# A change to a kernel

A Trainium2 kernel in Tile. Each change is traced through the code before it is run; then its result is given, and at the end why.

## The inputs

From the reference program:

~~~python
kernel_name = 'mk_adj_resnorm_d4_adj_256_8a2271'
~~~

The reference program's inputs, by name, type and shape:

~~~text
x: float32 [128, 64, 256]
adj: float32 [128, 64, 64]
nodemask: float32 [128, 64]
L0_gnn_W1: float32 [5, 256, 512]
L0_gnn_b1: float32 [5, 512]
L0_gnn_W2: float32 [5, 512, 256]
L0_gnn_b2: float32 [5, 256]
L0_gnn_fusion_w: float32 [5]
L1_gnn_W: float32 [256, 256]
L1_gnn_b: float32 [256]
L2_gnn_W: float32 [256, 256]
L2_gnn_conv_w: float32 [4]
L2_gnn_conv_b: float32 [1]
L3_gnn_weight: float32 [5, 256, 256]
L3_gnn_w_ih: float32 [768, 256]
L3_gnn_w_hh: float32 [768, 256]
L3_gnn_b_ih: float32 [768]
L3_gnn_b_hh: float32 [768]
~~~

## The kernel

This version passes the check below. Parts that the changes do not touch are left out, as marked.

~~~python
from contextlib import ExitStack, nullcontext
import numpy as np
import concourse.bass as bass
import concourse.tile as tile
from concourse import mybir
from concourse._compat import with_exitstack
F32 = mybir.dt.float32
AF = mybir.ActivationFunctionType
ALU = mybir.AluOpType
AX = mybir.AxisListType
PSUM = bass.MemoryType.PSUM
B, N, D, HID, L = 128, 64, 256, 512, 5
NG, NJ = 5, 25
GROUPS = [
    list(range(25)),
    [0, 1, 2, 3, 4, 5, 6, 7, 8],
    [0, 9, 10, 11, 12, 13, 14],
    [6, 7, 8, 12, 13, 14],
    [3, 4, 5, 9, 10, 11],
]
CB = 8
H = CB * N // 2
NCH = B // CB
NP = CB // 2
NE = 15
RUNS = [[(0, 25)], [(0, 9)], [(0, 1), (9, 6)], [(6, 3), (12, 3)], [(3, 3), (9, 3)]]
PER = [5, 14, 16, 21, 21]
TR = max(n * len(g) for n, g in zip(PER, GROUPS))
def kind(g, nb):
    return min(g, 3) + (g > 2 and nb < PER[g])
class Unit:
    def __init__(self, g, first):
        self.g, self.n = g, len(GROUPS[g])
        self.tiles = [(b, min(PER[g], B - b)) for b in range(first, min(B, first + 4 * PER[g]), PER[g])]
        self.rows = [nb * self.n for _, nb in self.tiles]
        self.off = [sum(self.rows[:t]) for t in range(len(self.tiles))]
        self.cols = sum(self.rows)
        self.b0, self.nb = first, sum(nb for _, nb in self.tiles)
        self.same, t = [], 0
        while t < len(self.tiles):
            nb = self.tiles[t][1]
            u = t + sum(m == nb for _, m in self.tiles[t:])
            self.same.append((slice(t, u), nb, nb * self.n, kind(g, nb)))
            t = u
UNITS = [Unit(g, b) for g in (1, 2, 3, 4, 0) for b in range(0, B, 4 * PER[g])]
NU = len(UNITS)
# ... lines 47 to 52 stand in the diff
    tc: tile.TileContext,
    x: bass.AP,
    adj: bass.AP,
# ... lines 56 to 75 left out
):
    nc = tc.nc
    wp = ctx.enter_context(tc.tile_pool(name="wp", bufs=1))
    small = ctx.enter_context(tc.tile_pool(name="small", bufs=4))
    keep = ctx.enter_context(tc.tile_pool(name="keep", bufs=1))
    pg = ctx.enter_context(tc.tile_pool(name="pg", bufs=5, space=PSUM))
    pt = ctx.enter_context(tc.tile_pool(name="pt", bufs=3, space=PSUM))
    dram = ctx.enter_context(tc.tile_pool(name="dram", bufs=1, space=bass.MemoryType.DRAM))
    def const(src, shape, name, eng=None, pool=wp):
        t = pool.tile(shape, F32, name=name)
        (eng or nc.sync).dma_start(t, src)
        return t
# ... lines 88 to 101 stand in the diff
        for p in range(n):
            nc.vector.bn_stats(st[:r, p, :], y[:r, p, :])
            nc.vector.bn_aggr(mv[:r, p, :], st[:r, p, :])
        ve = small.tile([128, NP], F32, name="ve")
        nc.vector.tensor_scalar(ve[:r, :n], mv[:r, :n, 1], EPS_LN, None, op0=ALU.add)
        return mv, ve
    def norm_root(mv, ve, by="v", n=NP, r=128):
        by = (by * n)[:n]
        rs = small.tile([128, NP], F32, name="rs")
        nc.gpsimd.tensor_tensor(rs[:r, :n], ve[:r, :n], mhalf[:r, :n], ALU.pow)
        nb = None
        if "a" in by:
            nb = small.tile([128, NP], F32, name="nb")
            nc.vector.scalar_tensor_tensor(nb[:r, :n], mv[:r, :n, 0], -1.0, rs[:r, :n], op0=ALU.mult, op1=ALU.mult)
        return mv, rs, nb
    def norm_apply(y, mv, rs, nb, by="v", n=NP, r=128):
        by = (by * n)[:n]
        for p in range(n):
            v = y[:r, p, :]
            if by[p] == "a":
                nc.scalar.activation(v, v, AF.Identity, bias=nb[:r, p : p + 1], scale=rs[:r, p : p + 1])
            else:
                e = nc.vector if by[p] == "v" else nc.gpsimd
                e.tensor_scalar(v, v, mv[:r, p, 0:1], rs[:r, p : p + 1], op0=ALU.subtract, op1=ALU.mult)
# ... lines 126 to 136 left out
    mhalf = wp.tile([128, NP], F32, name="mhalf")
# ... lines 138 to 141 left out
    def psum(name):
        return pt.tile([128, 512], F32, tag="pt", name=name)
# ... lines 144 to 149 left out
        aB = keep.tile([128, NP, N], F32, name="aB", bufs=1)
        ac = adj[c * CB : (c + 1) * CB].rearrange("(p two) n m -> two n p m", two=2)
        for two in range(2):
            b = slice(two * N, (two + 1) * N)
            nc.sync.dma_start(Ab[b, :, b], ac[two])
        for two in range(2):
# ... lines 156 to 162 left out
    def load_x(c):
        xt = keep.tile([128, NP, D], F32, name="xt", bufs=5)
        b = c * CB
        for two in range(2):
            for o, m, v in ((0, NJ, xa[b // XP][b % XP : b % XP + CB]), (NJ, N - NJ, xb[b : b + CB])):
                nc.sync.dma_start(
                    xt[two * N + o : two * N + o + m], v.rearrange("(p two) n d -> two n p d", two=2)[two]
                )
        xts[c] = xt
    def halves(x):
        return lambda q, k: x[:, q, k * 128 : (k + 1) * 128]
    def gather(src, m, name, pool=keep, tag="ag", bufs=1):
        a = pool.tile([128, 2, NP * 128], F32, tag=tag, name=name, bufs=bufs)
        for k in range(2):
            p = psum("pa")
            for q in range(NP):
                nc.tensor.matmul(p[:, q * 128 : (q + 1) * 128], src(q, k), m[:, q, :], start=True, stop=True)
            with tc.high_priority():
                nc.scalar.copy(a[:, k, :], p)
        return a
    adjs, xts = {}, {}
# ... lines 184 to 277 stand in the diff
        for g in gens:
            yield from g
# ... lines 280 to 282 left out
    with ExitStack() as c0:
        w0 = c0.enter_context(tc.tile_pool(name="w0", bufs=1))
        work = c0.enter_context(tc.tile_pool(name="work0", bufs=1))
        W1 = w0.tile([128, NG, 2, HID], F32, name="W1")
        W2 = w0.tile([128, NG, 4, D], F32, name="W2")
        F = w0.tile([128, 2, B, NE], F32, name="F")
        later = {}
        loads, A, AG, HG, S2, Z, XO = {}, {}, {}, {}, {}, {}, {}
        def load0(i, after=None):
# ... lines 292 to 298 stand in the diff
            for t, (b0, nb) in enumerate(u.tiles):
                row = 0
# ... lines 301 to 307 stand in the diff
                    qx.dma_start(xg[rows, t, :], x[b, f, :])
            if after == "later":
# ... lines 310 to 314 left out
        def prep(i):
# ... lines 316 to 319 left out
            AT = work.tile([TR, 4, TR], F32, name="AT", bufs=4)
            p = psum0("pT").rearrange("p (t n) -> p t n", t=4)
            scale, last = [], evictions[-1] if evictions else None
            for ts, nb, r, k in u.same:
# ... lines 324 to 333 left out
                deg = small.tile([TR, w], F32, name="deg")
# ... lines 335 to 337 left out
                for ps in parts:
# ... lines 339 to 347 left out
                    for t in range(ps.start, ps.stop):
                        nc.tensor.transpose(p[:r, t, :r], A0[:r, t, :r], ident[:r, :r])
                    d = dinv[:, ps.start - ts.start : ps.stop - ts.start, None]
                    scale.append((AT[:r, ps, :r], p[:r, ps, :r], d.to_broadcast([r, n, r])))
# ... lines 352 to 357 stand in the diff
            AT, xg = A[i]
            ag0 = work.tile([128, 2, 512], F32, name="ag0", bufs=2)
            for ks in ((0, 1),) if not i else ((0,), (1,)):
                ps = [psum0("pa0") for _ in ks]
# ... lines 362 to 375 left out
            hg = (keep if i % 2 else work).tile([128, 4, 512], F32, tag="NI", name="hg", bufs=1)
# ... lines 377 to 463 left out
            t = keep.tile([128, NP, D], F32, tag="xt", name="xo", bufs=5)
# ... lines 465 to 472 left out
        zero = keep.tile([128, 4, 512], F32, tag="NI", name="zero", bufs=1)[:, 0, :]
        nc.vector.memset(zero, 0.0)
        eye0 = w0.tile([TR, 5, NJ], F32, name="eye0")
        block0 = w0.tile([TR, 5, TR], F32, name="block0")
# ... lines 477 to 479 left out
        for _ in range(WARM):
            nc.tensor.matmul(p, zero[:, :128], zero, start=True, stop=True)
        nc.scalar.dma_start(block0[:, 1:2], c_block0[:, 1:2])
        ident = const(c_ident, [128, 128], "ident", nc.scalar)
# ... lines 484 to 487 left out
        b2c = const(b2.rearrange("g (k p) -> p (g k)", p=128), [128, NG * 2], "b2", nc.scalar, w0)
        fw = spread(fusion_w, NG, "fw", w0, nc.scalar)
        def load_first(g):
            nc.sync.dma_start(W1[:, g], w1[g].rearrange("(k p) e -> p k e", p=128))
# ... lines 492 to 497 stand in the diff
                for k in range(2):
                    nc.tensor.matmul(
                        p[:, j, :], wls[l][:, k, j * 128 : (j + 1) * 128], ih[:, q, k, :], start=k == 0, stop=k == 1
# ... lines 501 to 505 left out
        def early_stage(i, place):
            for _ in range(places.count((i - g0, place))):
                next(early)
        def stage(f, i, first=0):
            if first <= i < NU:
# ... lines 511 to 518 stand in the diff
            early_stage(i, 0)
            stage(support, i)
# ... lines 521 to 524 left out
            stage(finish, i - 1, g0)
            early_stage(i, 1)
            if i == -1:
                hidden(0)
# ... lines 529 to 535 stand in the diff
                    later[1]()
# ... lines 537 to 553 stand in the diff
                        f(o)
            if i == 0:
                with tc.issue_after(evictions[-1].ins):
                    nc.vector.memset(F, 0.0)
                with tc.issue_after(evictions[2].ins):
# ... lines 559 to 567 left out
                    gw = w0.tile([128, NG], F32, name="gw")
                    nc.vector.tensor_scalar(gw, fe, fr, None, op0=ALU.mult)
                    gb2 = w0.tile([128, NG, 2], F32, name="gb2")
# ... lines 571 to 578 stand in the diff
                    L1W = const_later(l1w.rearrange("(k p) e -> p k e", p=128), [128, 2, D], "L1W")
                    L2W = const_later(l2wT.rearrange("(k p) e -> p k e", p=128), [128, 2, D], "L2W")
                    bih = const_later(bihT, [128, 6], "bih")
                    bhh = const_later(bhhT, [128, 6], "bhh")
                    mask = const_later(maskT, [128, B // 2], "mask")
                brz = wp.tile([128, 4], F32, name="brz")
            elif i == 4:
                with tc.issue_after(evictions[5].ins):
                    nc.vector.tensor_add(brz, bih[:, 0:4], bhh[:, 0:4])
# ... lines 588 to 606 stand in the diff
                for c in (0, 1):
                    load_x(c)
            elif i == g0 + 3:
                load_adj(1)
        for _ in early:
            pass
    work = ctx.enter_context(tc.tile_pool(name="work", bufs=1, reuse_waits="tile"))
    WHH = work.tile([128, 3, 7, 128], F32, name="WHH")
    V = [work.tile([128, 3, 7, 128], F32, name=f"V{l}") for l in range(L)]
# ... lines 616 to 621 left out
        wv = whhT.rearrange("(k p) (q e) -> k p q e", p=128, q=3)
# ... lines 623 to 646 left out
    def sums(a, name):
        t = work.tile([128, 4, H], F32, tag="T" + name, name="T" + name, bufs=2)
        nc.gpsimd.tensor_sub(t[:, 0:2, :], a[:, :, H:], a[:, 0, :].rearrange("p (s n) -> p s n", s=2))
        nc.gpsimd.tensor_sub(t[:, 2, :], a[:, 1, H:], t[:, 0, :])
        nc.gpsimd.tensor_sub(t[:, 3, :], a[:, 1, :H], t[:, 2, :])
        return t
    class Gates:
# ... lines 654 to 656 left out
        def multiply(self, bank, i):
            for g, side in enumerate(self.sides):
                for m, (w, q, a, t) in enumerate(side):
                    rhs = {
                        1: a[:, 0, :H], 2: a[:, 1, :H], 3: a[:, 1, H:], 4: t[:, 3, :], 5: t[:, 0, :], 6: t[:, 2, :],
                        7: t[:, 1, :],
                    }[i]
                    nc.tensor.matmul(
                        bank[:, g, :], w[:, q, i - 1, :], rhs, start=i in (1, 2, 5) and g == 0 and m == 0,
                        stop=m == len(side) - 1, skip_group_check=True,
                    )
# ... lines 668 to 694 stand in the diff
            self.xt, self.A01 = state.pop(c)
        def transpose(self, src, k, name):
            p = psum(name)
            for q in range(NP):
                nc.tensor.transpose(p[:, q * 128 : (q + 1) * 128], src(q, k), ident)
            return p
        def state_of_layer2(self, k):
            if k:
                self.hT = work.tile([128, 2, NP * 128], F32, tag="hT", name="hT", bufs=3)
            p = self.transpose(lambda q, k: self.xt[:, q, k * 128 : (k + 1) * 128], k, "pT3")
            nc.scalar.copy(self.hT[:, k, :], p)
            if not k:
# ... lines 707 to 712 stand in the diff
                    t.rearrange("p a q n -> p q a n"),
                    self.xt[:, :, j * 128 : (j + 1) * 128].rearrange("p q (a i) -> p q a i", a=NP),
                )
                hb = dram.tile([NP, NP, NP, 32, 32], F32, name="hb2", bufs=2)
# ... lines 717 to 726 stand in the diff
            if self.l:
                h = self.h
# ... lines 729 to 813 stand in the diff
                return
            j, f = part[i]
            for q in range(2):
                v = self.RZ[:, q, j, f]
                nc.scalar.activation(
                    v, self.g.a[:, q, :] if i == 4 else v, AF.Sigmoid, bias=brz[:, 2 * q + j : 2 * q + j + 1]
                )
            nc.scalar.activation(self.keep_n[:, j, f], v, AF.Identity, bias=1.0, scale=-1.0)
            (nc.vector if i == 3 else nc.gpsimd).tensor_mul(v, v, self.hT[:, j, f])
# ... lines 823 to 840 left out
            mv = small.tile([128, NP, 2], F32, name="mv")[:, :2]
# ... lines 842 to 855 left out
            rs = small.tile([128, NP], F32, name="rs")[:, :2]
# ... lines 857 to 862 left out
                nb = small.tile([128, NP], F32, name="nb")[:, :2]
# ... lines 864 to 877 left out
        def output(self):
            for q in range(NP):
                m = self.c * NP + q
                y = self.xt[:, q, :].rearrange("p (j a i) -> p j a i", j=2, a=NP)
# ... lines 882 to 888 stand in the diff
            elif norm:
                mv, rs, _ = norm
                nb = small.tile([128, NP], F32, name="nb")
                nc.vector.scalar_tensor_tensor(nb, mv[:, :, 0], -1.0, rs, op0=ALU.mult, op1=ALU.mult)
                with tc.issue_after(tanhs[-1].ins):
                    norm_apply(self.xt, mv, rs, nb, "a")
            else:
                layernorm(self.xt, "a")
            for h in range(2):
                nc.sync.dma_start(ov[self.c][:, 2 * h : 2 * h + 2], self.xt[:, 2 * h : 2 * h + 2])
    rows = []
    weights = fold()
    for c in (0, 1):
        for _ in range(4):
# ... lines 903 to 907 left out
        next(weights)
        rows[c].messages()
    for _ in weights:
# ... lines 911 to 974 stand in the diff
                for _ in filler:
                    pass
                u = s // L + 2
# ... lines 978 to 1000 stand in the diff
    norms.append(x.last_out(1))
    for half in range(2):
        x.last_store(half, *norms[half])
def _constants():
    ident = np.eye(128, dtype=np.float32)
    block = np.zeros((TR, 5, TR), np.float32)
    eye = np.zeros((TR, 5, NJ), np.float32)
    for g, nb in [(0, PER[0]), (1, PER[1]), (2, PER[2]), (3, PER[3]), (3, B % PER[3])]:
# ... lines 1009 to 1053 left out
~~~

## The check

Each version is built for the chip and then run in the instruction-level simulator with its race detector on. The run must end, and the outputs must be finite and agree with the reference within bounds. A version can fail by a data race, a semaphore race, a deadlock, NaN or inf, wrong values, a read of memory that it has not written, or a refusal by the build. The simulator fills memory that was never written with NaN and refuses most reads of bytes that still belong to an earlier tile. Tile gives a tile its slot at its first write; tiles of one tag take their slots in the order in which the code first writes them, while other ready work may be reordered; a deadlock over slots is found when the kernel is built.

## Change 1, to the kernel above

~~~diff
--- before.py
+++ after.py
@@ -47,6 +47,29 @@
 XP = 40
 EPS_LN = 1e-5
 WARM = 4
+ORDERS = {
+    "p": """
+u3 u4 R1 r1 t7 p R2 u7 l R5 h f0 f1 e R6 r6 d0 N1 A2 n1 N2 B2 p S2 N6 R7 X2 r7
+n6 T2 p N5 R4 y A7 U2 N7 S7 n7 p S4 R3 B7 A3 N4 S3 X7 d1 N3 B3 X3 X4 G p T4 T3
+""",
+    "8": """
+u4 l R1 R5 R2 t7 u3 f0 u7 e r1 R6 f1 N1 h p n1 p N2 d1 A2 r6 B2 N6 S2 d0 R7 N5
+r7 X2 p n6 A7 R4 N7 p y n7 R3 B7 S4 S7 N4 A3 T2 X7 X4 N3 S3 B3 X3 U2 p T4 G T3
+""",
+    "9": """
+u4 t7 l R1 R5 p R2 r1 u7 A2 u3 f0 h d0 R6 f1 p r6 p N1 d1 n1 N2 S2 B2 X2 R7 N6
+r7 N5 n6 T2 N7 A7 U2 y R4 n7 R3 p S4 S7 e B7 N4 A3 S3 G N3 p X7 X4 B3 X3 p T4
+T3
+""",
+    "0": """
+l u4 t7 u3 R1 u7 R5 f0 R2 r1 R6 f1 N1 A2 h n1 r6 N2 S2 N6 R7 n6 B2 y N5 r7 p X2
+N7 d0 T2 A7 n7 p B7 p e d1 U2 S7 R4 R3 A3 G S4 N4 p S3 N3 B3 X4 X3 T4 X7 T3
+""",
+    "1": """
+u4 p t7 u3 f0 R1 R2 u7 R5 h l r1 f1 R6 r6 N1 N2 e n1 A2 N6 d0 R7 S2 B2 n6 r7 N5
+p A7 N7 X2 n7 d1 T2 y p R4 B7 p R3 S7 A3 U2 S4 N3 B3 N4 S3 G X7 X3 X4 T4 T3 p
+""",
+}
 @with_exitstack
 def gnn_stack(
     ctx: ExitStack,
@@ -88,14 +111,18 @@
     def spread(src, n, name, pool=wp, eng=None):
         return const(bass.AP(tensor=src.tensor, offset=src.offset, ap=[[0, 128], [1, n]]), [128, n], name, eng, pool)
     powers, evictions, relus, tanhs = [], [], [], []
-    def inv_sqrt(v, n, p, name):
+    def inv_sqrt_begin(v, n, p, name):
         s = small.tile([p, n], F32, name=name + "s")
         nc.vector.scalar_tensor_tensor(s, v, 0.0, v, op0=ALU.is_equal, op1=ALU.add)
         r = small.tile([p, n], F32, name=name + "r")
         powers.append(nc.gpsimd.tensor_tensor(r, s, mhalf[:p, :n], ALU.pow))
+        return v, r, n, p, name
+    def inv_sqrt_end(v, r, n, p, name):
         o = small.tile([p, n], F32, name=name + "o")
         nc.vector.scalar_tensor_tensor(o, v, 0.0, r, op0=ALU.not_equal, op1=ALU.mult)
         return o
+    def inv_sqrt(*a):
+        return inv_sqrt_end(*inv_sqrt_begin(*a))
     def norm_stats(y, n=NP, r=128):
         st = small.tile([128, NP, 6], F32, name="st")
         mv = small.tile([128, NP, 2], F32, name="mv")
@@ -184,94 +211,119 @@
     state = {}
     Ab = keep.tile([128, NP, 128], F32, name="Ab")
     AT1 = keep.tile([128, NP, 128], F32, name="AT1")
+    poly0 = keep.tile([128, NP, 128], F32, name="poly0")
     def mid(c, first=False):
         aB = adjs.pop(c)
         A01 = keep.tile([128, NP, 128], F32, name="A01", bufs=4)
-        with tc.issue_after(evictions[-1].ins):
-            for two in range(2):
-                b = slice(two * N, (two + 1) * N)
-                nc.vector.transpose(AT1[b, :, b], aB[b])
-        nc.vector.tensor_scalar(A01, Ab, 0.0, None, op0=ALU.not_equal)
+        with tc.issue_after(evictions[-1].ins) if first else nullcontext():
+            aT = keep.tile([128, NP, N], F32, name="aT", bufs=1)
+            nc.vector.transpose(aT, aB)
+        with tc.issue_after(evictions[-1].ins) if first else nullcontext():
+            nc.vector.tensor_scalar(A01, Ab, 0.0, None, op0=ALU.not_equal)
+        if not first:
+            yield
         rsum = small.tile([128, NP], F32, name="rsum")
-        with tc.issue_after(evictions[-1].ins):
+        with tc.issue_after(evictions[-1].ins) if first else nullcontext():
             nc.vector.tensor_reduce(rsum, Ab, AX.X, ALU.add)
         rdeg = small.tile([128, NP], F32, name="rdeg")
         nc.vector.tensor_scalar(rdeg, rsum, 1.0, None, op0=ALU.add)
+        root = inv_sqrt_begin(rdeg, NP, 128, "d1")
         rinv = small.tile([128, NP], F32, name="rinv")
         nc.vector.tensor_scalar(rinv, rsum, 1e-9, None, op0=ALU.add)
         nc.vector.reciprocal(rinv, rinv)
         nc.vector.tensor_scalar(rsum, rsum, 1e-9, None, op0=ALU.add)
-        dg = keep.tile([128, NP, 128], F32, name="dg", bufs=1)
+        if not first:
+            yield
+        dg = keep.tile([128, NP, N], F32, name="dg", bufs=1)
         nc.vector.tensor_mul(
-            dg, ident[:, None, :].to_broadcast([128, NP, 128]), rsum[:, :, None].to_broadcast([128, NP, 128])
+            dg, eyec[:, None, :].to_broadcast([128, NP, N]), rsum[:, :, None].to_broadcast([128, NP, N])
         )
+        poly = keep.tile([128, NP, N], F32, tag="poly", name="poly3", bufs=2)
+        nc.scalar.activation(poly, dg, AF.Identity, scale=cw[:, 2:3])
         An = keep.tile([128, NP, 128], F32, name="An", bufs=1)
         nc.vector.tensor_mul(An, Ab, rinv[:, :, None].to_broadcast([128, NP, 128]))
         yield
-        poly = keep.tile([128, NP, 128], F32, tag="poly", name="poly3", bufs=2)
-        nc.scalar.activation(poly, dg, AF.Identity, scale=cw[:, 2:3])
-        dinv1 = inv_sqrt(rdeg, NP, 128, "d1")
+        dinv1 = inv_sqrt_end(*root)
         with tc.high_priority():
-            nc.vector.scalar_tensor_tensor(poly, AT1, cw[:, 3:4], poly, op0=ALU.mult, op1=ALU.add)
-        nc.vector.tensor_add(AT1, AT1, ident[:, None, :].to_broadcast([128, NP, 128]))
+            nc.vector.scalar_tensor_tensor(poly, aT, cw[:, 3:4], poly, op0=ALU.mult, op1=ALU.add)
+        if not first:
+            yield
+        nc.vector.tensor_add(aT, aT, eyec[:, None, :].to_broadcast([128, NP, N]))
         for two in range(2):
             b = slice(two * N, (two + 1) * N)
-            nc.vector.tensor_mul(AT1[b, :, b], AT1[b, :, b], dinv1[b, :, None].to_broadcast([N, NP, N]))
+            nc.vector.tensor_mul(AT1[b, :, b], aT[b], dinv1[b, :, None].to_broadcast([N, NP, N]))
         yield
-        xt = xts.pop(c)
-        p = psum("pp").rearrange("p (q n) -> p q n", q=NP)
-        for q in range(NP):
-            nc.tensor.matmul(p[:, q, :], An[:, q, :], poly[:, q, :], start=True, stop=True)
-        poly = keep.tile([128, NP, 128], F32, tag="poly", name="poly1", bufs=2)
-        with tc.high_priority():
-            nc.vector.scalar_tensor_tensor(poly, dg, cw[:, 1:2], p, op0=ALU.mult, op1=ALU.add)
-        ag = gather(halves(xt), AT1, "ag1")
-        if not first:
-            yield
-        nc.vector.tensor_add(xt, xt, l1bs[:, None, :].to_broadcast([128, NP, D]))
-        p = psum("pp").rearrange("p (q n) -> p q n", q=NP)
-        for q in range(NP):
-            nc.tensor.matmul(p[:, q, :], An[:, q, :], poly[:, q, :], start=True, stop=True)
-        poly = keep.tile([128, NP, 128], F32, tag="poly", name="poly0", bufs=2)
-        with tc.high_priority():
-            nc.vector.scalar_tensor_tensor(poly, dg, cw[:, 0:1], p, op0=ALU.mult, op1=ALU.add)
-        yield
-        for u in range(NP // 2):
+        def power(poly, k):
+            p = psum("pp")[:, : NP * N].rearrange("p (q n) -> p q n", q=NP)
+            for q in range(NP):
+                nc.tensor.matmul(p[:, q, :], An[:, q, :], poly[:, q, :], start=True, stop=True)
+            if k:
+                poly = keep.tile([128, NP, N], F32, tag="poly", name=f"poly{k}", bufs=2)
+                with tc.high_priority():
+                    nc.vector.scalar_tensor_tensor(poly, dg, cw[:, k : k + 1], p, op0=ALU.mult, op1=ALU.add)
+                return poly
+            for two in range(2):
+                b = slice(two * N, (two + 1) * N)
+                with tc.high_priority():
+                    nc.vector.scalar_tensor_tensor(
+                        poly0[b, :, b], dg[b], cw[b, 0:1], p[b], op0=ALU.mult, op1=ALU.add
+                    )
+            return poly0
+        def product(u, W):
             p = psum("pd").rearrange("p (q d) -> p q d", q=2)
             for h in range(2):
                 q = 2 * u + h
                 for k in range(2):
                     nc.tensor.matmul(
-                        p[:, h, :], ag[:, k, q * 128 : (q + 1) * 128], L1W[:, k, :], start=k == 0, stop=k == 1
+                        p[:, h, :], ag[:, k, q * 128 : (q + 1) * 128], W[:, k, :], start=k == 0, stop=k == 1
                     )
+            return p
+        xt = xts.pop(c)
+        poly = power(poly, 1)
+        if not first:
+            yield
+        ag = gather(halves(xt), AT1, "ag1")
+        if not first:
+            yield
+        nc.vector.tensor_add(xt, xt, l1bs[:, None, :].to_broadcast([128, NP, D]))
+        if not first:
+            yield
+        poly = power(poly, 0)
+        yield
+        for u in range(NP // 2):
+            p = product(u, L1W)
             for h in range(2):
                 q = 2 * u + h
                 nc.vector.scalar_tensor_tensor(
                     xt[:, q, :], p[:, h, :], dinv1[:, q : q + 1], xt[:, q, :], op0=ALU.mult, op1=ALU.add
                 )
+            if not first:
+                yield
         norm = norm_stats(xt)
+        norm = norm_root(*norm)
         yield
-        norm_apply(xt, *norm_root(*norm))
+        norm_apply(xt, *norm)
         yield
         ag = gather(halves(xt), poly, "ag2")
         yield
         for u in range(NP // 2):
-            p = psum("pd").rearrange("p (q d) -> p q d", q=2)
-            for h in range(2):
-                q = 2 * u + h
-                for k in range(2):
-                    nc.tensor.matmul(
-                        p[:, h, :], ag[:, k, q * 128 : (q + 1) * 128], L2W[:, k, :], start=k == 0, stop=k == 1
-                    )
+            p = product(u, L2W)
             v = keep.tile([128, 2, D], F32, name="v", bufs=1)
             for h in range(2):
                 q = 2 * u + h
-                nc.scalar.activation(v[:, h, :], p[:, h, :], AF.Identity, bias=cb, scale=rinv[:, q : q + 1])
-            nc.vector.scalar_tensor_tensor(v, v, 0.2, v, op0=ALU.mult, op1=ALU.max)
+                nc.scalar.activation(
+                    v[:, h, :], p[:, h, :], AF.Identity, bias=cb, scale=rinv[:, q : q + 1]
+                )
+                nc.vector.scalar_tensor_tensor(v[:, h], v[:, h], 0.2, v[:, h], op0=ALU.mult, op1=ALU.max)
+            if not first:
+                yield
             nc.vector.tensor_add(xt[:, 2 * u : 2 * u + 2, :], v, xt[:, 2 * u : 2 * u + 2, :])
+        if not first:
+            yield
         norm = norm_stats(xt)
+        norm = norm_root(*norm)
         yield
-        norm_apply(xt, *norm_root(*norm))
+        norm_apply(xt, *norm)
         state[c] = (xt, A01)
         yield
     def both(*gens):
@@ -292,7 +344,7 @@
             u = UNITS[i]
             qa = {0: [nc.sync, nc.scalar, nc.gpsimd, nc.sync], 1: [nc.sync, nc.scalar]}.get(i, [nc.sync])
             qx = nc.gpsimd if i < 3 else nc.sync
-            a = work.tile([TR, 4, NJ], F32, name="a", bufs=3)
+            a = work.tile([TR, 4, NJ], F32, name="a", bufs=3) if u.g == 1 else None
             xg = work.tile([TR, 4, D], F32, name="xg", bufs=6)
             w = u.n if u.g < 2 else NE
             runs = []
@@ -301,7 +353,7 @@
                 for f, m in RUNS[u.g]:
                     runs.append((slice(row, row + nb * m), t, slice(b0, b0 + nb), slice(f, f + m)))
                     row += nb * m
-            for rows, t, b, f in runs:
+            for rows, t, b, f in runs if u.g == 1 else ():
                 qa[t % len(qa)].dma_start(a[rows, t, :w], adj[b, f, 0:w])
             def nodes():
                 for rows, t, b, f in runs:
@@ -352,6 +404,75 @@
             for v in scale:
                 with tc.high_priority():
                     evictions.append(nc.vector.tensor_mul(*v))
+            A[i] = AT, xg
+        def norm_all():
+            nc.vector.tensor_add(AL, AL, eye1[:, None, :].to_broadcast([128, 32, 32]))
+            deg, s, r = (AU.rearrange("p b n -> p (b n)")[:, 128 * v : 128 * v + 128] for v in range(3))
+            all_deg, deg = deg, deg.rearrange("p (g b) -> p g b", g=4)
+            seg = AU[:, 16:20, :].rearrange("p b n -> p (b n)").rearrange("p (b s) -> p b s", s=4)
+            nc.vector.tensor_reduce(seg, AL[:, :, 3:15].rearrange("p b (s m) -> p b s m", m=3), AX.X, ALU.add)
+            nc.vector.tensor_add(deg[:, 2, :], seg[:, :, 1], seg[:, :, 3])
+            nc.vector.tensor_add(deg[:, 3, :], seg[:, :, 0], seg[:, :, 2])
+            nc.vector.tensor_add(deg[:, 1, :], seg[:, :, 2], seg[:, :, 3])
+            nc.vector.tensor_add(deg[:, 1, :], deg[:, 1, :], AL[:, :, 0])
+            nc.vector.tensor_reduce(deg[:, 0, :], AL[:, :, 0:NJ], AX.X, ALU.add)
+            nc.vector.scalar_tensor_tensor(s, all_deg, 0.0, all_deg, op0=ALU.is_equal, op1=ALU.add)
+            o = w0.tile([128, 128], F32, name="roots")
+            return all_deg, s, r, o
+        def norm_root_of(g, all_deg, s, r, o):
+            v = slice(32 * max(g - 1, 0), 32 * max(g - 1, 0) + 32)
+            powers.append(nc.gpsimd.tensor_tensor(r[:, v], s[:, v], mhalf[:, :1].to_broadcast([128, 32]), ALU.pow))
+            nc.vector.scalar_tensor_tensor(o[:, v], all_deg[:, v], 0.0, r[:, v], op0=ALU.not_equal, op1=ALU.mult)
+            return o
+        def norm_group(g, dinv):
+            n, o = len(GROUPS[g]), 0
+            d = dinv.rearrange("p (g b) -> p g b", g=4)[:, max(g - 1, 0), :, None]
+            S = AS[len(nts) % 2]
+            for f, m in RUNS[g]:
+                nc.vector.tensor_mul(S[:, :, f : f + m], AL[:, :, f : f + m], d.to_broadcast([128, 32, m]))
+            nc.vector.transpose(AU.rearrange("p b n -> p (b n)"), S.rearrange("p b n -> p (b n)"))
+            t = S
+            for f, m in RUNS[g]:
+                nc.vector.tensor_mul(t[:, :, o : o + m], AU[:, :, f : f + m], d.to_broadcast([128, 32, m]))
+                o += m
+            nts[g] = []
+            for f, m in RUNS[g]:
+                nt = dram.tile([B, m, n], F32, name=f"nt{g}{f}")
+                for v in range(4):
+                    nc.sync.dma_start(
+                        nt[32 * v : 32 * v + 32].rearrange("b j i -> j b i"), t[32 * v + f : 32 * v + f + m, :, :n]
+                    )
+                nts[g].append(nt)
+        def load_turned(i):
+            u = UNITS[i]
+            a = work.tile([TR, 4, NJ], F32, name="a", bufs=3)
+            for ts, nb, _, _ in u.same:
+                row, b0 = 0, u.tiles[ts.start][0]
+                w = ts.stop - ts.start
+                for nt, (_, m) in zip(nts[u.g], RUNS[u.g]):
+                    nc.sync.dma_start(
+                        a[row : row + nb * m, ts, : u.n],
+                        nt.rearrange("b m n -> (b m) n")[b0 * m : (b0 + w * nb) * m].rearrange("(t r) n -> r t n", t=w),
+                    )
+                    row += nb * m
+            turned[i] = a
+        def spread_out(i):
+            u = UNITS[i]
+            xg = loads.pop(i)[1]
+            a = turned.pop(i)
+            AT = work.tile([TR, 4, TR], F32, name="AT", bufs=4)
+            for ts, nb, r, k in u.same:
+                o, c, w = 0, 0, ts.stop - ts.start
+                for _, m in RUNS[u.g]:
+                    with tc.high_priority():
+                        last = nc.vector.tensor_mul(
+                            AT[:r, ts, o : o + nb * m].rearrange("p t (b n) -> p t b n", n=m),
+                            a[:r, ts, None, c : c + m].to_broadcast([r, w, nb, m]),
+                            block0[:r, None, k, o : o + nb * m].rearrange("p t (b n) -> p t b n", n=m)
+                            .to_broadcast([r, w, nb, m]),
+                        )
+                    o, c = o + nb * m, c + m
+                evictions.append(last)
             A[i] = AT, xg
         def aggregate(i):
             u = UNITS[i]
@@ -492,6 +613,11 @@
         def load_second(g):
             nc.sync.dma_start(W2[:, g], w2[g].rearrange("(k p) e -> p k e", p=128))
         load_first(1)
+        nts, turned = {}, {}
+        r1 = keep.tile([128, 2, 1024], F32, tag="RZ", name="AL", bufs=2).rearrange("p s (b n) -> p s b n", b=32)
+        r2 = keep.tile([128, 2, 1024], F32, tag="RZ", name="AU", bufs=2).rearrange("p s (b n) -> p s b n", b=32)
+        AL, AU, AS = r1[:, 0], r1[:, 1], [r2[:, 0], r2[:, 1]]
+        eye1 = w0.tile([128, 32], F32, name="eye1")
         def products(l, q):
             p = psum0("pf").rearrange("p (j e) -> p j e", j=2)
             for j in range(2):
@@ -511,8 +637,17 @@
                 f(i)
         g0 = next(i for i, u in enumerate(UNITS) if u.g == 0)
         for i in range(-2, NU + 1):
+            if i == 0:
+                with tc.issue_after(evictions[-1].ins):
+                    roots = norm_all()
+            if 0 <= i < 4:
+                g = (2, 3, 4, 0)[i]
+                norm_group(g, norm_root_of(g, *roots))
+            stage(load_turned, i + 3, 3)
             if i >= 0:
                 stage(load0, i + 3)
+            if i > 0:
+                stage(spread_out, i + 2)
             stage(add, i - 1)
             if i:
                 stage(aggregate, i + 1)
@@ -529,7 +664,8 @@
                 with tc.issue_after(evictions[1].ins):
                     prep(1)
             else:
-                stage(prep, i + 2)
+                if i <= 0:
+                    prep(i + 2)
                 stage(hidden, i + 1)
             if i == -2:
                 with tc.issue_after(powers[0].ins):
@@ -537,17 +673,32 @@
                 nc.scalar.dma_start(block0[:, 2:3], c_block0[:, 2:3])
                 load_second(1)
                 load0(2, powers[0])
+                with tc.issue_after(powers[0].ins):
+                    nc.gpsimd.memset(r2, 0.0)
+                    for v in range(4):
+                        b = slice(32 * v, 32 * v + 32)
+                        nc.gpsimd.dma_start(eye1[b], c_ident[b, b])
+                for v in range(4):
+                    b = slice(32 * v, 32 * v + 32)
+                    nc.sync.dma_start(AL[b], adj[b, 0:32, 0:32].rearrange("b i j -> i b j"))
                 load_first(2)
             elif i == -1:
+                with tc.issue_after(powers[-1].ins):
+                    nc.gpsimd.memset(F, 0.0)
                 load_second(2)
                 load_first(3)
                 for ks in (slice(3, 5), slice(0, 1)):
                     nc.sync.dma_start(block0[:, ks], c_block0[:, ks])
             elif i == 0:
                 load_second(3)
+                pass
             elif i < 5:
                 (load_first, load_second)[(i - 1) % 2]((4, 0)[(i - 1) // 2])
             early_stage(i, 2)
+            if i > 4:
+                with tc.issue_after(powers[-1].ins):
+                    for m in moves[3 * (i - 5) : 3 * (i - 4)]:
+                        nc.gpsimd.dma_start(*m)
             for f, j in ((store_others, i - 1), (others, i), (load_others, i + 2)):
                 for o in range(10):
                     if min(o + 1, 9) == j:
@@ -571,8 +722,12 @@
                     nc.vector.tensor_mul(gb2, b2c.rearrange("p (g k) -> p g k", k=2), gw[:, :, None].to_broadcast([128, NG, 2]))
             elif i == 1:
                 with tc.issue_after(powers[-1].ins):
-                    for t in (Ab, AT1):
+                    for t in (Ab, AT1, poly0):
                         nc.gpsimd.memset(t, 0.0)
+                    eyec = wp.tile([128, N], F32, name="eyec")
+                    for two in range(2):
+                        b = slice(two * N, (two + 1) * N)
+                        nc.gpsimd.dma_start(eyec[b], c_ident[b, b])
                     cw = spread(conv_w, 4, "cw", eng=nc.gpsimd)
                     cb = spread(conv_b, 1, "cb", eng=nc.gpsimd)
                     l1bs = spread(l1b, D, "l1bs", eng=nc.gpsimd)
@@ -588,19 +743,17 @@
                 ih = keep.tile([128, 4, 2, D], F32, tag="RZ", name="ih", bufs=2)
                 wl = keep.tile([128, 4, 2, D], F32, tag="RZ", name="wl", bufs=2)
                 wls = [wl[:, l] for l in range(4)] + [ih[:, 3]]
-                with tc.issue_after(powers[-1].ins):
-                    for q in range(3):
-                        nc.gpsimd.dma_start(ih[:, q], wihT[:, q * D : (q + 1) * D].rearrange("(k p) e -> p k e", p=128))
-                    for l in range(L):
-                        if l:
-                            wv = wlT[l].rearrange("(k p) (j a i) -> p k j a i", p=128, j=2, a=NP)
-                            for k in range(2):
-                                for j in range(2):
-                                    nc.gpsimd.dma_start(
-                                        wls[l][:, k].rearrange("p (a j i) -> p j a i", a=NP, j=2)[:, j], wv[:, k, j]
-                                    )
-                        else:
-                            nc.gpsimd.dma_start(wls[l], wlT[l].rearrange("(k p) e -> p k e", p=128))
+                moves = []
+                for q in range(3):
+                    moves.append((ih[:, q], wihT[:, q * D : (q + 1) * D].rearrange("(k p) e -> p k e", p=128)))
+                for l in range(L):
+                    if l:
+                        wv = wlT[l].rearrange("(k p) (j a i) -> p k j a i", p=128, j=2, a=NP)
+                        for k in range(2):
+                            for j in range(2):
+                                moves.append((wls[l][:, k].rearrange("p (a j i) -> p j a i", a=NP, j=2)[:, j], wv[:, k, j]))
+                    else:
+                        moves.append((wls[l], wlT[l].rearrange("(k p) e -> p k e", p=128)))
             elif i == g0:
                 load_adj(0)
             elif i == g0 + 1:
@@ -668,27 +821,20 @@
         def bank(self, s):
             return pg.tile([128, 2, H], F32, tag="pg", name=f"p{s}{self.name}")
         def product(self, i):
-            C = self.C
             if i == 1:
                 self.a = self.bank("a")
-            if i in (1, 6, 7, 4):
-                self.multiply(self.a, i)
-                if i != 4:
-                    c = self.copies[i] = work.tile([128, 2, H], F32, tag="copy", name=f"c{i}", bufs=4)
-                    with tc.high_priority():
-                        nc.scalar.copy(c, self.a)
-                if i == 7:
-                    nc.vector.tensor_add(C[:, :, 1, H:], self.d, self.copies.pop(7))
-            elif i == 2:
-                b = self.bank("b")
-                self.multiply(b, i)
-                nc.vector.tensor_add(C[:, :, 0, :H], b, self.copies.pop(1))
-            else:
-                if i == 5:
-                    self.d = self.bank("d")
-                self.multiply(self.d, i)
-                if i == 3:
-                    nc.vector.tensor_add(C[:, :, 0, H:], self.d, self.copies.pop(6))
+            if i == 2:
+                self.b = self.bank("b")
+            if i == 5:
+                self.d = self.bank("d")
+            self.multiply(self.b if i == 2 else self.d if i in (5, 3) else self.a, i)
+        def copy(self, i):
+            c = self.copies[i] = work.tile([128, 2, H], F32, tag="copy", name=f"c{i}", bufs=4)
+            with tc.high_priority():
+                nc.scalar.copy(c, self.a)
+        def sum(self, i):
+            v = self.C[:, :, 1, H:] if i == 7 else self.C[:, :, 0, :H] if i == 2 else self.C[:, :, 0, H:]
+            nc.vector.tensor_add(v, self.b if i == 2 else self.d, self.copies.pop({7: 7, 2: 1, 3: 6}[i]))
     class Chunk:
         def __init__(self, c):
             self.c, self.l, self.last = c, 0, False
@@ -707,6 +853,7 @@
                 self.th = sums(self.hT, "h")
         def state_by_transfer(self):
             self.hT = work.tile([128, 2, NP * 128], F32, tag="hT", name="hT", bufs=3)
+            hbs = []
             for j in range(2):
                 t = work.tile([128, NP, NP, 32], F32, tag="flip2", name="flip2", bufs=2)
                 nc.vector.transpose(
@@ -717,10 +864,12 @@
                 nc.sync.dma_start(
                     hb.rearrange("a q r i n -> (r i) (a q) n"), t.rearrange("p a q n -> p (a q) n")
                 )
+                hbs.append(hb)
+            for j in range(2):
                 for a in range(NP):
                     nc.sync.dma_start(
                         self.hT[32 * a : 32 * (a + 1), j, :].rearrange("p (g n) -> p g n", n=32),
-                        hb[a].rearrange("q r i n -> i (q r) n"),
+                        hbs[j][a].rearrange("q r i n -> i (q r) n"),
                     )
         def messages(self):
             src = halves(self.xt)
@@ -729,85 +878,76 @@
                 src = lambda q, k: h[:, q, 2 * k : 2 * k + 2, :]
             self.agg = gather(src, self.A01, "agg", work, "agg", 2)
             self.ta = sums(self.agg, "a")
-        def rz(self, i):
-            if i == 1:
+        def begin(self, name):
+            if name == "rz":
                 self.RZ = keep.tile([128, 2, 2, NP * 128], F32, tag="RZ", name="RZ", bufs=2)
                 self.g = Gates(
                     self.RZ, [[(WHH, q, self.hT, self.th), (V[self.l], q, self.agg, self.ta)] for q in (0, 1)], "rz"
                 )
-            self.g.product(i)
-            if self.last:
-                self.last_rz(i)
+            else:
+                self.NI = keep.tile([128, 2, 2, NP * 128], F32, tag="NI", name="NI", bufs=1)
+                self.gn = Gates(
+                    self.NI, [[(V[self.l], 2, self.agg, self.ta)], [(WHH, 2, self.hT, self.th)]], "n"
+                )
+                self.hn = self.NI[:, 1]
+                if self.l < L - 1:
+                    self.hn = work.tile([128, 2, NP * 128], F32, tag="hT", name="hn", bufs=3)
+        def part(self, i):
+            return {2: (0, slice(0, H)), 7: (1, slice(H, 2 * H)), 4: (1, slice(0, H)), 3: (0, slice(H, 2 * H))}[i]
         def sigmoid(self, i):
-            j, f = {2: (0, slice(0, H)), 7: (1, slice(H, 2 * H)), 4: (1, slice(0, H)), 3: (0, slice(H, 2 * H))}[i]
+            j, f = self.part(i)
             for q in range(2):
                 v = self.RZ[:, q, j, f]
                 nc.scalar.activation(
                     v, self.g.a[:, q, :] if i == 4 else v, AF.Sigmoid, bias=brz[:, 2 * q + j : 2 * q + j + 1]
                 )
-        def n(self, i):
-            if i == 1:
-                self.NI = keep.tile([128, 2, 2, NP * 128], F32, tag="NI", name="NI", bufs=1)
-                self.gn = Gates(
-                    self.NI, [[(V[self.l], 2, self.agg, self.ta)], [(WHH, 2, self.hT, self.th)]], "n"
-                )
-            self.gn.product(i)
-        def new(self, i):
-            I, n = self.NI[:, 0], self.NI[:, 1]
-            lo, hi = slice(0, H), slice(H, 2 * H)
-            if i == 2:
-                if self.l < L - 1:
-                    self.hn = work.tile([128, 2, NP * 128], F32, tag="hT", name="hn", bufs=3)
-                else:
-                    self.hn = n
-                self.reset(0, lo, I[:, 0, lo], n[:, 0, lo])
-                self.update(0, lo)
-            elif i == 7:
-                self.reset(1, hi, I[:, 1, hi], n[:, 1, hi])
-                self.update(1, hi)
-            elif i == 4:
-                with tc.high_priority():
-                    self.reset(1, lo, self.gn.a[:, 0, :], self.gn.a[:, 1, :])
-                    self.update(1, lo)
-                    self.flip(0)
-            elif i == 3:
-                with tc.high_priority():
-                    self.reset(0, hi, I[:, 0, hi], n[:, 0, hi])
-                    self.update(0, hi)
-                    self.flip(1)
-                if self.l < L - 1:
-                    self.hT = self.hn
-                    self.th = sums(self.hT, "h")
+        def gate(self, i):
+            j, f = self.part(i)
+            if i == 4:
+                self.reset(j, f, self.gn.a[:, 0, :], self.gn.a[:, 1, :])
+            else:
+                self.reset(j, f, self.NI[:, 0, j, f], self.NI[:, 1, j, f])
+        def tanh(self, i):
+            j, f = self.part(i)
+            n = self.NI[:, 1, j, f]
+            nc.scalar.activation(n, n, AF.Tanh, bias=bih[:, 4 + j : 5 + j])
+        def update(self, i):
+            j, f = self.part(i)
+            n, d, z = self.NI[:, 1, j, f], self.RZ[:, 0, j, f], self.RZ[:, 1, j, f]
+            nc.vector.tensor_sub(d, self.hT[:, j, f], n)
+            nc.vector.tensor_mul(d, d, z)
+            nc.vector.tensor_add(self.hn[:, j, f], d, n)
+        def end(self):
+            if self.l < L - 1:
+                self.hT = self.hn
+                self.th = sums(self.hT, "h")
         def flip(self, half):
             if self.c == NCH - 2 and self.l == L - 1:
                 return
             if not half:
-                self.h = work.tile([128, NP, NP, 64], F32, name="h", bufs=2)
+                self.h, self.hb = work.tile([128, NP, NP, 64], F32, name="h", bufs=2), []
             t = work.tile([128, NP, 2, 2, 32], F32, tag="flip", name="flip", bufs=2)
             nc.vector.transpose(
                 t.rearrange("p r q j f -> p q j r f"),
                 self.hn[:, :, half * H : (half + 1) * H].rearrange("p j (q r f) -> p q j r f", q=2, r=NP),
             )
             hb = dram.tile([NP, 2, NP, 32, 64], F32, name="hb", bufs=4)
+            self.hb.append(hb)
             nc.sync.dma_start(
                 hb.rearrange("r q a n c -> (a n) (r q) c"), t.rearrange("p r q j f -> p (r q) (j f)")
             )
+        def fetch(self, half):
+            if self.c == NCH - 2 and self.l == L - 1:
+                return
             for r in range(NP):
                 nc.sync.dma_start(
                     self.h[32 * r : 32 * (r + 1), 2 * half : 2 * half + 2].rearrange("p q a c -> p (q a) c"),
-                    hb[r].rearrange("q a n c -> n (q a) c"),
+                    self.hb[half][r].rearrange("q a n c -> n (q a) c"),
                 )
         def reset(self, j, f, i, h):
             n, r = self.NI[:, 1], self.RZ[:, 0]
             nc.vector.scalar_tensor_tensor(n[:, j, f], h, bhh[:, 4 + j : 5 + j], r[:, j, f], op0=ALU.add, op1=ALU.mult)
             nc.vector.tensor_add(n[:, j, f], i, n[:, j, f])
-        def update(self, j, f=slice(0, 2 * H)):
-            e = nc.vector
-            n, d, z = self.NI[:, 1, j, f], self.RZ[:, 0, j, f], self.RZ[:, 1, j, f]
-            nc.scalar.activation(n, n, AF.Tanh, bias=bih[:, 4 + j : 5 + j])
-            e.tensor_sub(d, self.hT[:, j, f], n)
-            e.tensor_mul(d, d, z)
-            e.tensor_add(self.hn[:, j, f], d, n)
         def last_rz(self, i):
             part = {2: (0, slice(0, H)), 7: (1, slice(H, 2 * H)), 4: (1, slice(0, H)), 3: (0, slice(H, 2 * H))}
             if i not in part:
@@ -882,7 +1022,17 @@
                 h = self.h[:, q].rearrange("p a (j i) -> p j a i", j=2)
                 for j in range(2):
                     nc.vector.scalar_tensor_tensor(y[:, j], h[:, j], mask[:, m : m + 1], y[:, j], op0=ALU.mult, op1=ALU.add)
-            self.norm = norm_stats(self.xt)
+                if q % 2:
+                    yield
+            norm = norm_stats(self.xt)
+            norm = norm_root(*norm)
+            yield
+            mv, rs, _ = norm
+            nb = small.tile([128, NP], F32, name="nb")
+            nc.vector.scalar_tensor_tensor(nb, mv[:, :, 0], -1.0, rs, op0=ALU.mult, op1=ALU.mult)
+            self.norm = mv, rs, nb
+            self.close()
+            yield
         def close(self, norm=None):
             if self.c < NCH - 2:
                 norm_apply(self.xt, *self.norm, "a")
@@ -911,64 +1061,60 @@
         pass
     load_adj(2)
     load_x(2)
-    before = ended = closing = None
-    coming = []
+    before = None
+    coming, outputs = [], []
     filler = iter(())
+    def piece():
+        while outputs:
+            try:
+                return next(outputs[0])
+            except StopIteration:
+                outputs.pop(0)
+        next(filler, None)
     def step(s):
-        nonlocal before, ended, closing, filler
+        nonlocal before, filler
         x, w = rows[s % 2], before
         nxt = coming.pop() if coming else None
-        x.rz(1)
+        do = {
+            "R": lambda i: (i == 1 and x.begin("rz"), x.g.product(i)),
+            "N": lambda i: (i == 1 and x.begin("n"), x.gn.product(i)),
+            "r": lambda i: x.g.copy(i), "n": lambda i: x.gn.copy(i),
+            "A": lambda i: x.g.sum(i), "B": lambda i: x.gn.sum(i),
+            "S": x.sigmoid, "X": x.gate, "T": x.tanh, "U": x.update, "F": x.flip,
+        }
         if w:
-            w.new(3)
-        if closing:
-            closing.close()
-        closing, ended = ended, None
-        if nxt:
-            nxt.th = sums(nxt.hT, "h")
-        x.rz(2)
-        x.rz(5)
-        if s % (2 * L):
-            next(filler, None)
-        x.rz(6)
-        x.sigmoid(2)
-        x.n(1)
-        x.n(2)
-        x.rz(7)
-        x.new(2)
-        c = s // (2 * L) * 2 + {3: 3, 8: 4}.get(s % (2 * L), NCH)
-        if c < NCH:
-            load_adj(c)
-            load_x(c)
-        x.n(6)
-        x.sigmoid(7)
-        if closing:
-            closing.norm = norm_root(*closing.norm, "a")
-        if x.l == L - 1 and x.c + 2 < NCH:
-            coming.append(Chunk(x.c + 2))
-            coming[-1].state_by_transfer()
-        x.n(5)
-        x.rz(4)
-        x.sigmoid(4)
-        next(filler, None)
-        x.n(7)
-        x.rz(3)
-        if w and w.l < L - 1:
-            w.l += 1
-            w.messages()
-        elif w:
-            if nxt:
-                nxt.messages()
-                rows[(s + 1) % 2] = nxt
-            w.output()
-            ended = w
-        x.sigmoid(3)
-        x.new(7)
-        x.n(4)
-        x.n(3)
-        x.new(4)
+            do |= {"x": w.gate, "t": w.tanh, "u": w.update, "f": w.flip, "d": w.fetch}
+        for o in ORDERS[{8: "8", 9: "9", 0: "0", 1: "1"}.get(s % (2 * L), "p")].split():
+            k, i = o[0], int(o[1:] or 0)
+            if k in do:
+                do[k](i)
+            elif k == "e" and w:
+                w.end()
+            elif k == "h" and nxt:
+                nxt.th = sums(nxt.hT, "h")
+            elif k == "p":
+                piece()
+            elif k == "l":
+                c = s // (2 * L) * 2 + {3: 3, 8: 4}.get(s % (2 * L), NCH)
+                if c < NCH:
+                    load_adj(c)
+                    load_x(c)
+            elif k == "y" and x.l == L - 1 and x.c + 2 < NCH:
+                coming.append(Chunk(x.c + 2))
+                coming[-1].state_by_transfer()
+            elif k == "G" and w:
+                if w.l < L - 1:
+                    w.l += 1
+                    w.messages()
+                else:
+                    if nxt:
+                        nxt.messages()
+                        rows[(s + 1) % 2] = nxt
+                    outputs.append(w.output())
         before = x
-    ordered = {mybir.EngineType.Activation, mybir.EngineType.SP, mybir.EngineType.Pool}
+    ordered = {
+        mybir.EngineType.Activation, mybir.EngineType.SP, mybir.EngineType.Pool, mybir.EngineType.DVE,
+    }
     with tc.manual_schedule(engines=ordered):
         for s in range(NCH * L - 1):
             if s % (2 * L) == 0:
@@ -978,23 +1124,36 @@
                 if u < NCH:
                     filler = both(mid(u), mid(u + 1))
             step(s)
+        while outputs:
+            piece()
     x, w = rows[1], before
     x.last = True
     x.keep_n = keep.tile([128, NP, D], F32, tag="xt", name="wz", bufs=5).rearrange("p q d -> p (q d)")
     x.keep_n = x.keep_n.rearrange("p (j n) -> p j n", j=2)
-    x.rz(1)
-    w.new(3)
-    x.rz(2)
+    x.begin("rz")
+    def rz(i):
+        x.g.product(i)
+        if i in (1, 6, 7):
+            x.g.copy(i)
+        if i in (2, 7, 3):
+            x.g.sum(i)
+        x.last_rz(i)
+    rz(1)
+    with tc.high_priority():
+        for o in ORDERS["9"].split():
+            if o[0] in "xtu":
+                {"x": w.gate, "t": w.tanh, "u": w.update}[o[0]](int(o[1:]))
+    rz(2)
     x.hn = work.tile([128, 2, NP * 128], F32, tag="hT", name="hn", bufs=3)
     x.NI = keep.tile([128, 2, 2, NP * 128], F32, tag="NI", name="NI", bufs=1)
     for i in (6, 5, 7):
-        x.rz(i)
+        rz(i)
     w.turn(1)
-    x.rz(4)
+    rz(4)
     w.turn(0)
     norm = norm_root(*norm_stats(w.xt))
     x.last_n(0)
-    x.rz(3)
+    rz(3)
     x.last_n(1)
     norms = [x.last_out(0)]
     w.close(norm)
~~~

### Trace

1. Hunks in order.
- `ORDERS`: five token strings.
- `inv_sqrt` is split into begin and end.
- `mid`: compact `aT`, `dg`, `poly` of `[128, NP, N]`, a fixed `poly0`, more yields for non-first calls.
- `load0`: `a` only for group 1. New `norm_all`, `norm_root_of`, `norm_group`, `load_turned`, `spread_out`.
- `AL`, `AU`, `AS` in two tiles of tag "RZ"; `eye1`; the unit loop calls the new helpers.
- `F` memset on gpsimd; `moves` spread over i > 4; `eyec`.
- `Gates`, `Chunk`: product, copy, sum, gate, tanh, update, flip and fetch become separate; `output` is a generator.
- `step` interprets tokens; DVE joins `ordered`; the tail uses `rz(i)`.

2. Gate chains. Bank a must run 1, copy, 6, copy, 7, copy, 4; bank d must be read by sum 7 before product 3 adds to it. String "p": `R1 r1 … R6 r6 … R7 … r7 … R4`, and `A7` precedes `R3`; `n7` precedes `N4`, `B7` precedes `N3`. "8", "9" and "0" keep this. In "1" `N3` stands before `N4`, but these use banks d and a, and `B7` is earlier than `N3`. Each `X` follows its `S` and its sum, or `N4` for `X4`. Chains intact.

3. Slots in the step. Six "pg" tiles share five slots; the sixth is first written at `N5`, and `A2` and `B2` precede it in all five strings, so a slot is free. Tag "copy": in "0" the live set before `B2` is n1, r6, n6, three of four. "NI" has one slot, first written at `B2`; the previous owner's `f0 f1`, `t7` and `u7` come earlier in every string. "hT": at `U2` the live ones are x.hT, w's new one and x.hn, three of three, with w's old one released by the `u` tokens.

4. Filler counts. A non-first `mid` yields 19 times, two make 38. The `p` counts are 5 ("p"), 5 ("8"), 6 ("9"), 3 ("0"), 5 ("1"). First group: before `l` in step 3 there are 3+5+5+1 = 14 calls, so `mid(3)` has not yet popped `adjs[3]`. Later groups lose four pieces to each `output`: steps 10 and 11 give one filler call each, step 13 reaches 8 before `l`, step 18 has 36 before `y`, step 19 has 40 before `y`. Since 40 ≥ 38, `state.pop` finds its chunk. `load_adj(5)` at step 13 overwrites `Ab` after `mid(4)` has made 8 calls, past its last `Ab` read at call 3.

5. The first mids. With `first` the yields number eight before and eight after, so `places` still fits. `An` is block diagonal (the `Ab` memset), so a product with the stacked `[128, 64]` form equals the block product. `poly0` has its off-diagonal blocks zeroed by `for t in (Ab, AT1, poly0)`. `eyec` is written at i = 1, and `load_adj(0)` comes at i = 9. Several `start=True` products in one bank are sound here: the Trainium skill's PSUM page says that `first_mm` clears bits, not data, and these products do not accumulate.

6. Units. Group 1 is units 0–2, group 2 is 3–4, group 3 is 5–6, group 4 is 7–8, group 0 is 9–15; NU = 16. i = 0: `norm_group(2)`, `load_turned(3)`; i = 1: `norm_group(3)`, `load_turned(4)`, `spread_out(3)`; i = 2: `norm_group(4)`, `load_turned(5)`; i = 3: `norm_group(0)`, `load_turned(6)`. Each turned unit's group has been stored before its load. The second `nc.vector.memset(F, 0.0)` at i = 0 writes zero over zero as far as the printed lines show. The lines that call `products` are left out, so its order against `moves` cannot be read.

7. Degrees. `AL[32v+i, b, j]` is adj of batch 32v+b. `seg` covers columns 3–5, 6–8, 9–11, 12–14. Index 1 (group 2) is column 0 + seg2 + seg3, index 2 (group 3) is seg1 + seg3, index 3 (group 4) is seg0 + seg2, index 0 is columns 0–24. These match `RUNS`. At this moment the sums are right.

8. Where do these sums live? `deg, s, r = (AU.rearrange("p b n -> p (b n)")[:, 128 * v : 128 * v + 128] for v in range(3))`. They are views of `AU`: `all_deg` at flat 0–127, `s` at 128–255, `r` at 256–383. Only `o` has its own tile, `roots`. `norm_all` runs once, at i = 0, and returns the views; the root itself is taken per group: `norm_root_of` reads `s[:, v]` and `all_deg[:, v]` for one 32-column slice.

9. Does something write `AU` between two calls? `norm_group` does: `nc.vector.transpose(AU.rearrange("p b n -> p (b n)"), S.rearrange("p b n -> p (b n)"))` covers all 1024 columns. At i = 0, `norm_root_of(2)` reads slice 32–63 while it is good, `o[:, 32:64]` is right, then `norm_group(2)` replaces all of `AU`. At i = 1, `norm_root_of(3)` reads `s[:, 64:96]`, which is flat 192–223 of `AU`, now batch column 6 of the transposed `S`; `all_deg[:, 64:96]` is flat 64–95, batch column 2. Tile orders these accesses as the code writes them, so no race arises; the later read simply gets the transposed data, on every schedule.

10. The values. For group 2, `S` was zeroed by `nc.gpsimd.memset(r2, 0.0)` and receives only columns 0 and 9–14. After the 32×32 transpose, partition 32v+j of `AU` holds column j, so partitions with j = 6, 7, 8 are all zero. There `s` = 0, and the guard `op0=ALU.is_equal, op1=ALU.add` is not repeated, so `pow(0, -0.5)` is inf. `all_deg` on these partitions is 0 too, so `(0 != 0) * inf` is 0 · inf = NaN in `o`.

11. Does it reach the result? Group 3 is `[(6, 3), (12, 3)]`: rows 6–8 are used. `norm_group(3)` multiplies `AL[:, :, f : f + m]` by that `d`, so `S` has NaN in rows 6–8; the transpose and second multiply carry it to the stored `nt`, `load_turned(5)` and `spread_out(5)` put it into `AT`, which `aggregate` consumes. Partitions 12–14 had nonzero columns, but zero adjacency entries would give inf there also.

12. Could a later write repair `s` or `all_deg`? `norm_all` is under `if i == 0`, and the loop at i = 1, 2, 3 calls only `norm_group(g, norm_root_of(g, *roots))`. Nothing rewrites these views. Groups 4 and 0 are likewise rooted on clobbered data. The bytes have been written and belong to the same tile, so no read of unwritten or foreign memory is reported.

13. Weighing. Token orders, slots and filler counts close. The certain fault is the reuse of `AU` as transpose target while `s` and `all_deg` are needed for three more groups; it gives 0 to the power −0.5 and then 0 · inf at i = 1. The forecast is NaN or inf on the way, ahead of merely wrong finite values.

Verdict before the run: it produces NaN or inf (chance of passing: 5 in 100).

### Result

The version produced NaN or inf.

~~~text
NonfiniteError: AL_131 has 3968 nonfinite elements, 96.875%
~~~

## Trying a fix

Steps 9 and 10 found it. `AL_131` is likely the tile named "AL", which holds `AU`; 4096 elements fit `r[:, v]`, 3968 likely being `pow` results of zeros. All roots must be taken before the first `norm_group`, which needs no extra SBUF.

~~~diff
--- before.py
+++ after.py
@@ -641,7 +641,8 @@
                 with tc.issue_after(evictions[-1].ins):
                     roots = norm_all()
+                    for g in (2, 3, 4, 0):
+                        dinv = norm_root_of(g, *roots)
             if 0 <= i < 4:
-                g = (2, 3, 4, 0)[i]
-                norm_group(g, norm_root_of(g, *roots))
+                norm_group((2, 3, 4, 0)[i], dinv)
             stage(load_turned, i + 3, 3)
             if i >= 0:
~~~

All four slices of `o` are now computed while `all_deg` and `s` still hold degrees, and `roots` lies outside `AU`, so the later transposes cannot spoil it. No tile is added and the number of `powers` entries stays four. Their earlier position changes what `powers[-1]` orders at i = 1. The remaining risk is a second fault in the long token schedule or the turned loads, hidden until now; the printed chains look sound. Chance of passing: 77 in 100.

The patched version passed the check.

The pass confirms that taking the four roots ahead of the first `norm_group` removes the nonfinite values; it does not confirm which instruction the message meant, and the patched version was not run on a chip. The patch cures the fault and gives up the spread of the roots over i = 0 to 3. "All roots must be taken" is too strong: moving `all_deg` and `s` out of `AU` is another place to mend. The four `powers` entries are those of `norm_root_of` alone; `inv_sqrt_begin` appends to the same list.

## Why change 1 failed

Rule, from the code: values that a later group still has to read must not lie in scratch that an earlier group overwrites. The patched version keeps `all_deg` and `s` in `AU`, but reads them for the last time before the first overwrite. Before the change, `inv_sqrt` took its own `small` tiles at each call, so no transpose wrote over a root's inputs. A chip would be harmed too: the overwrite is in program order, and the checker only reports its values.

The trace in hindsight. Steps 8 to 10 decided it: views in `AU`, the transpose over them, inf from `s` = 0. The result bears out step 13's forecast of NaN or inf ahead of merely wrong finite values.

False: step 4, "3 ("0")". String "0" has four `p` tokens (after `r7`, `n7`, `B7`, `N4`). So "3+5+5+1 = 14" is 15; steps "10 and 11 give one filler call each" is one and two; "step 13 reaches 8 before `l`" is 9; "36 before `y`" is 37; "40 before `y`" is 41. Its conclusions stand: 15 is below the 20th call that starts `mid(3)`, 9 is past call 3, and 41 ≥ 38.

Step 6 left `products` against `moves` open on left-out lines. The patched version passes with both as they were, which shows no fault there but does not print the order.

To carry over. When work done per unit is hoisted into one early computation whose results are read in later trips, check each result's storage against every scratch write between its computation and its last read, following views back to the tile they share.
